# A change to a kernel

A Trainium2 kernel in raw Bass. Each change is traced through the code before it is run; then its result is given, and at the end why.

## The inputs

The reference program's inputs, by name, type and shape:

~~~text
x: float32 [8, 128, 512]
ctx_4096: float32 [8, 128, 512]
mask_BxSxS2_bk0: bool [8, 128, 128]
L0_attn_conv_w: float32 [3, 512, 384]
L0_attn_conv_b: float32 [384]
L0_attn_wq: float32 [128, 16, 64]
L0_attn_bq: float32 [16, 64]
L0_attn_wk: float32 [128, 16, 64]
L0_attn_bk: float32 [16, 64]
L0_attn_wv: float32 [128, 16, 64]
L0_attn_bv: float32 [16, 64]
L0_attn_wo: float32 [16, 64, 128]
L0_attn_bo: float32 [128]
L0_attn_proj_w: float32 [128, 512]
L0_attn_proj_b: float32 [512]
L0_xattn_position_bias: float32 [32, 128, 128]
L0_xattn_ln_weight: float32 [512]
L0_xattn_w_q: float32 [4096, 512]
L0_xattn_w_k: float32 [4096, 512]
L0_xattn_w_v: float32 [4096, 512]
L0_xattn_w_out: float32 [512, 4096]
L0_ffn_A: float32 [8, 16, 512]
L0_ffn_B: float32 [8, 512, 16]
L0_ffn_Wr: float32 [8, 512]
L0_ffn_br: float32 [8]
~~~

## The kernel

This version passes the check below. Parts that the changes do not touch are left out, as marked.

~~~python
from contextlib import ExitStack
import concourse.bass as bass
from concourse import mybir
F32 = mybir.dt.float32
F32R = mybir.dt.float32r
BF16 = mybir.dt.bfloat16
I32 = mybir.dt.int32
U8 = mybir.dt.uint8
ALU = mybir.AluOpType
ACT = mybir.ActivationFunctionType
AX_X = mybir.AxisListType.X
P = 128
B = 8
D = 512
KT = D // P
TOK = B * P
HALF = TOK // 2
HB = B // 2
PAIRS = 8
ITEMS = 2 * PAIRS
XH = 32
GROUP = 4
GROUPS = XH // GROUP
E = 8
R = 16
PROJ_I = 10
# ... lines 27 to 29 left out
EPS = 1e-5
# ... lines 31 to 33 left out
RING = 4
N_CONV = CONV * KT
WO_AT, PROJ_AT, CTX_AT = 6, 8, 9
# ... lines 37 to 42 stand in the diff
    with ExitStack() as ctx:
        def sb(name, shape, dt=F32):
            return ctx.enter_context(nc.sbuf_tensor(name, shape, dt))
        def sem(name):
            return ctx.enter_context(nc.semaphore(name))
        r_a = sb("r_a", [P, 8192], F32R)
        r_x = sb("r_x", [P, 2 * KT * B * PAD], F32R)
# ... lines 50 to 54 left out
        xpad_r = r_x[:, :].rearrange("p (s k b t) -> p s k b t", s=2, k=KT, b=B)
# ... lines 56 to 60 left out
        xt_r = r_x[:, 0:2 * KT * TOK].rearrange("p (s k t) -> p s k t", s=2, k=KT)
# ... lines 62 to 64 left out
        acc = sb("acc", [P, B, D])
        vals = sb("vals", [P, 2, HB, D])
        va = vals[:, :, :, :].rearrange("p u b c -> p (u b c)").rearrange("p (b c) -> p b c", b=HB)
        qt = sb("qt", [P, HALF])
        kt_ = sb("kt", [P, HALF])
        sc = sb("sc", [P, 2, 2, HB, P])
        scb = sc[:, 0, 0, :, :]
        pt = sb("pt", [P, 2, HALF])
        hb = [sc[:, 0, 1, :, :].rearrange("p b k -> p (b k)"), sc[:, 1, 0, :, :].rearrange("p b k -> p (b k)"),
# ... lines 74 to 76 left out
        projb_b, lnw_b = bmrow[:, 0, :], bmrow[:, 1, :]
        maskb = sb("maskb", [P, B, P], BF16)
        mask_u = sb("mask_u", [P, B, P], U8)
        anyv = sb("anyv", [P, B])
# ... lines 81 to 84 left out
        cb = sb("cb", [P, 3])
        bqs, bks, bvs, bos = sb("bqs", [P, PAIRS]), sb("bks", [P, PAIRS]), sb("bvs", [P, PAIRS]), sb("bos", [P, 1])
        aws = sb("aws", [P, KT, P + E])
        bws = sb("bws", [P, D])
        brs = sb("brs", [P, E])
        st = sb("st", [P, B, 6])
        mv = sb("mv", [P, B, 2])
# ... lines 92 to 98 stand in the diff
        scratch = sb("scratch", [P, 1])
        lg = sb("lg", [P, HB, E])
        lmx = sb("lmx", [P, HB])
        lsum = sb("lsum", [P, HB])
        lr = sb("lr", [P, HB])
        scw = sb("scw", [P, HB, E])
        bank = [ctx.enter_context(nc.psum_tensor(f"bank{i}", [P, 512], F32)) for i in range(8)]
        S2, T2, PVB, J0, J1, Y = bank[0:2], bank[2:4], bank[4], bank[5], bank[6], bank[7]
# ... lines 107 to 112 stand in the diff
        cst_ld, mask_ld, lnw_ld = sem("cst_ld"), sem("mask_ld"), sem("lnw_ld")
        w_ld = [sem(f"w_ld{i}") for i in range(RING)]
        pb_ld = [sem(f"pb_ld{h}") for h in range(GROUP)]
        w_hi, w_lo = sem("w_hi"), sem("w_lo")
        tap_ld = [sem(f"tap_ld{t}") for t in range(CONV)]
# ... lines 118 to 125 stand in the diff
        s_mm, s_max, s_exp, s_rcp, s_norm = sem("s_mm"), sem("s_max"), sem("s_exp"), sem("s_rcp"), sem("s_norm")
        t_mm, pt_even, pt_odd, pv_mm, o_hi, o_lo, wo_mm, y_hi, y_lo, pj_mm, pj_add = (
            sem("t_mm"), sem("pt_even"), sem("pt_odd"), sem("pv_mm"), sem("o_hi"), sem("o_lo"), sem("wo_mm"),
            sem("y_hi"), sem("y_lo"), sem("pj_mm"), sem("pj_add"))
        xv_mm, xv_sb, xq_mm, xq_sb, xk_mm, xk_sb = (
            sem("xv_mm"), sem("xv_sb"), sem("xq_mm"), sem("xq_sb"), sem("xk_mm"), sem("xk_sb"))
        xs_mm, xs_max, xs_exp, xs_rcp, xs_norm, bm_rdy = (
            sem("xs_mm"), sem("xs_max"), sem("xs_exp"), sem("xs_rcp"), sem("xs_norm"), sem("bm_rdy"))
        xt_mm, xp_sb, xpv_mm, xo_hi, xo_lo, xo_mm, xo_add = (
            sem("xt_mm"), sem("xp_sb"), sem("xpv_mm"), sem("xo_hi"), sem("xo_lo"), sem("xo_mm"), sem("xo_add"))
# ... lines 136 to 141 stand in the diff
                   va[:, :, :].rearrange("p b c -> p (b c)")[:, 0:KT * CC],
                   va[:, :, :].rearrange("p b c -> p (b c)")[:, KT * CC:2 * KT * CC]]
        tap_r = r_c[:, :].rearrange("p (s t c) -> p s t c", s=2, t=CONV)
        staged = []
        for m, w in enumerate((wq, wk, wv)):
            for s in range(2):
                c = slice(s * D, s * D + D)
# ... lines 149 to 169 left out
        def _(sp):
            def load_static(pos, src, cols):
                if pos >= RING:
                    sp.wait_ge(w_lo, pos - RING + 1)
                dst = ring[:, slot_of(pos), 0:cols]
                if len(src.shape) == 3:
                    dst = dst.rearrange("p (j c) -> p j c", j=src.shape[1])
                sp.dma_start(dst, src).then_inc(w_ld[slot_of(pos)], 16)
            xv_ = x.rearrange("b t d -> t b d")
            sp.dma_start(acc[:, 0:HB, :], xv_[:, 0:HB, :]).then_inc(x_ld[0], 16)
            for t in range(CONV):
                sp.dma_start(tap_raw[t].rearrange("p (k c) -> p k c", k=KT), cw_v[:, t, :, :]).then_inc(tap_ld[t], 16)
            sp.dma_start(acc[:, HB:B, :], xv_[:, HB:B, :]).then_inc(x_ld[1], 16)
# ... lines 183 to 189 left out
            with sp.Fori(0, GROUPS - 1) as g:
                for j in range(PER_GROUP):
                    m, h, _, _ = group_item(j)
                    if m == "q":
                        sp.wait_ge(bm_rdy, 8 * g + 4 + h + 1)
                        sp.dma_start(pb[:, h, :], pos_v((g + 1) * GROUP, h)).then_inc(pb_ld[h], 16)
                    pos = G0 + PER_GROUP + j
                    sp.wait_ge(w_lo, PER_GROUP * g + pos - RING + 1)
                    src = xw[m][bass.ds((g + 1) * GROUP + h, 1), :, :].rearrange("a p c -> (a p) c")
                    sp.dma_start(ring[:, slot_of(pos), :], src).then_inc(w_ld[slot_of(pos)], 16)
            for b in range(B):
                sp.wait_ge(f_add, b + 1)
                sp.dma_start(out[b], acc[:, b, :]).then_inc(out_st, 16)
            sp.wait_ge(out_st, 16 * B)
        @block.gpsimd
        def _(pool):
            def split_hi(pos, dst, cols):
                pool.wait_ge(w_ld[slot_of(pos)], 16 * (pos // RING + 1))
                nc.gpsimd.tensor_copy(dst, ring[:, slot_of(pos), 0:cols]).then_inc(w_hi, 1)
# ... lines 209 to 217 left out
            for p_ in range(WO_AT + 2):
                _, hi, _, cols = staged[p_]
                split_hi(p_, hi, cols)
            pool.wait_ge(cst_ld, 16 * N_CST)
            pool.wait_ge(xn_rdy, B)
            for b in range(B):
                nc.gpsimd.tensor_tensor(acc[:, b, :], acc[:, b, :], projb_b, ALU.add).then_inc(projb_add, 1)
            pool.wait_ge(cv_mm, 6)
            for p_ in range(PROJ_AT, G0):
                _, hi, _, cols = staged[p_]
                split_hi(p_, hi, cols)
            pool.wait_ge(mask_ld, 16)
            nc.gpsimd.tensor_scalar(maskb[:, :, :], mask_u[:, :, :], 1.0, -MASKED, ALU.subtract, ALU.mult)\
                .then_inc(mask_rdy, 1)
            def bias_mask(c, q):
                h, n = q % GROUP, q // GROUP % 2
                pool.wait_ge(pb_ld[h], 16 * c[1] + 16)
                nc.gpsimd.tensor_tensor(bm[:, q % 2, :, :], maskb[:, HB * n:HB * n + HB, :],
                                        pb[:, h, :].unsqueeze(1).broadcast_to((P, HB, P)), ALU.add)\
                    .then_inc(bm_rdy, 1)
            pool.wait_ge(mask_rdy, 1)
            pool.wait_ge(projb_add, B)
# ... lines 240 to 246 stand in the diff
                for q in range(1, 9):
                    c = 8 * g + q
                    if not last or q < 7:
                        pool.wait_ge(xs_max, 4 * c)
                        bias_mask((c + 1, g + (q + 1) // 8), (q + 1) % 8)
            with pool.Fori(0, GROUPS - 1) as g:
                group(g, False)
            group(GROUPS - 1, True)
        @block.scalar
        def _(act):
            def split_hi(pos):
                act.wait_ge(w_ld[slot_of(pos)], 16 * (pos // RING + 1))
                nc.scalar.activation(group_item(pos - G0)[2], ring[:, slot_of(pos), :], ACT.Copy).then_inc(w_hi, 1)
            def tile_hi(b):
                act.wait_ge(tp_mm, b + 1)
                nc.scalar.activation(xpad_r[:, 0, :, b, 1:1 + P],
                                     bank[b % 2][:, :].rearrange("p (k t) -> p k t", k=KT), ACT.Copy)\
                    .then_inc(xt_hi, 1)
            for t in range(CONV):
                act.wait_ge(tap_ld[t], 16)
                nc.scalar.activation(tap_r[:, 0, t, :], tap_raw[t], ACT.Copy).then_inc(tap_hi, 1)
# ... lines 268 to 273 left out
            for dst, src in small:
                act.dma_start(dst, src).then_inc(cst_ld, 16)
            act.dma_start(lnw_b, lnw.partition_broadcast(P)).then_inc(lnw_ld, 16)
            act.dma_start(mask_u[:, :, :], mask.rearrange("b q k -> q b k")).then_inc(mask_ld, 16)
# ... lines 278 to 289 left out
            for j in range(2, 5):
                conv_hi(j)
            def kh_out(i):
# ... lines 293 to 298 stand in the diff
                for e in range(2):
                    if e == 1 and i + 1 < ITEMS:
                        kh_out(i + 1)
# ... lines 302 to 314 stand in the diff
                    nc.scalar.activation(yt_r[:, 0, n * HALF:(n + 1) * HALF], Y[:, :], ACT.Identity,
                                         bias=bos[:, 0:1]).then_inc(y_hi, 1)
                if i == ITEMS:
                    act.wait_ge(xv_mm, 1)
                    nc.scalar.copy(vals[:, 0, 0, :], J0[:, :]).then_inc(xv_sb, 1)
                if 1 <= i <= ITEMS:
                    act.wait_ge(pv_mm, i)
                    p_ = (i - 1) % PAIRS
                    nc.scalar.activation(ot_r[:, (i - 1) % 2, 0, :], PVB[:, :], ACT.Identity,
                                         bias=bvs[:, p_:p_ + 1]).then_inc(o_hi, 1)
                if i % PAIRS == 0 and i < ITEMS:
# ... lines 326 to 362 stand in the diff
                    nc.scalar.copy(qt[:], J0[:, :]).then_inc(xq_sb, 1)
                if back:
                    act.wait_ge(xt_mm, c)
                    nc.scalar.copy(pt[:, 0, :], TX[:, :]).then_inc(xp_sb, 1)
# ... lines 367 to 372 stand in the diff
                if front:
                    for b in range(HB):
                        act.wait_ge(xs_max, 4 * c + b + 1)
                        t = scb[:, b, :]
                        nc.scalar.activation(t, t, ACT.Exp, scale=-1.0, bias=nmx[:, 0, b:b + 1],
                                             accum_out=sums[:, 0, b:b + 1]).then_inc(xs_exp, 1)
                    if front != "last":
                        act.wait_ge(xv_mm, c + 5)
# ... lines 381 to 391 stand in the diff
                act.wait_ge(tp_mm, 2 * B + b + 1)
                nc.scalar.copy(vals[:, 0, b % HB, :], TURN[b][:, :]).then_inc(xt_hi, 1)
            def gates(n):
                act.wait_ge(lg_rdy, n + 1)
                nc.scalar.activation(lg[:, :, :], lg[:, :, :], ACT.Exp).then_inc(lg_exp, 1)
            def turned(n):
# ... lines 398 to 400 left out
                nc.scalar.copy(kt_[:], GT[n][:, :]).then_inc(gt_sb, 1)
# ... lines 402 to 413 left out
        def _(dve):
            done = [0]
            def link(ins):
                done[0] += 1
                ins.then_inc(dve_seq, 1)
                dve.wait_ge(dve_seq, done[0])
# ... lines 420 to 423 left out
            def split_static(a, z):
                for p_ in range(a, z):
                    if p_ < G0:
                        _, hi, lo, cols = staged[p_]
                        split_lo(p_, 0, hi, lo, cols)
                    else:
                        _, _, hi, lo = group_item(p_ - G0)
                        split_lo(p_, 0, hi, lo, D)
            def rsqrt(cols):
                v, r, t = ve[:, cols], rs[:, cols], nt[:, cols]
                link(nc.vector.tensor_scalar(r.bitcast(I32), v.bitcast(I32), 1, None, ALU.logical_shift_right))
                link(nc.vector.tensor_scalar(r.bitcast(I32), r.bitcast(I32), -1.0, float(0x5F3759DF), ALU.mult, ALU.add))
                for _ in range(3):
# ... lines 437 to 449 stand in the diff
                cols = slice(HB * n, HB * n + HB)
                link(nc.vector.tensor_scalar(ve[:, cols], mv[:, cols, 1], EPS, None, ALU.add))
                rsqrt(cols)
# ... lines 453 to 468 stand in the diff
                    .then_inc(tap_lo, 1)
            def conv_rest(j):
                n, m = divmod(j, 3)
                t = slice(n * HALF, (n + 1) * HALF)
                dve.wait_ge(cv_hi, j + 1)
                nc.vector.scalar_tensor_tensor(qkv_r[:, 1, m, t], CB[j][:, :], cb[:, m:m + 1],
                                               qkv_r[:, 0, m, t].bitcast(F32), ALU.add, ALU.subtract)\
# ... lines 476 to 482 stand in the diff
            for b in range(2, HB + 2):
                norm_lo(b - 2)
                if b < HB:
                    norm_tile(b)
# ... lines 487 to 493 stand in the diff
            conv_rest(0)
            norm_lo(4)
            norm_tile(6)
# ... lines 497 to 505 left out
            def qh_out(i):
                dve.wait_ge(qh_mm, i + 1)
                nc.vector.tensor_scalar(qt[:], J0[:, :], bqs[:, i % PAIRS:i % PAIRS + 1], 0.125,
                                        ALU.add, ALU.mult).then_inc(qh_sb, 1)
            def group_rest(a, z):
                split_static(G0 + a, G0 + z)
# ... lines 512 to 521 stand in the diff
                    for k in range(8):
                        e, b = divmod(k, HB)
                        nc.vector.tensor_tensor_reduce(
                            sc[:, i % 2, e, b, :], S2[e][:, b * P:(b + 1) * P], causal[:], -1.0, BIG,
                            ALU.add, ALU.min, nmx[:, i % 2, k:k + 1]).then_inc(s_max, 1)
                if 1 <= i <= ITEMS:
                    dve.wait_ge(t_mm, i)
                    nc.vector.tensor_copy(pt[:, 1, :], T2[1][:, :]).then_inc(pt_odd, 1)
                if i + 1 < ITEMS:
                    qh_out(i + 1)
                if i < ITEMS:
                    for e in range(2):
                        k = slice(4 * e, 4 * e + 4)
                        dve.wait_ge(s_exp, 8 * i + 4 * e + 4)
                        nc.vector.reciprocal(rinv[:, k], sums[:, i % 2, k]).then_inc(s_rcp, 1)
                        dve.wait_ge(s_rcp, 2 * i + e + 1)
                        t = sc[:, i % 2, e, :, :]
                        nc.vector.tensor_tensor(t, t, rinv[:, k].unsqueeze(2).broadcast_to((P, HB, P)), ALU.mult)\
# ... lines 540 to 549 stand in the diff
                    dve.wait_ge(y_hi, n + 1)
                    nc.vector.scalar_tensor_tensor(yt_r[:, 1, t], Y[:, :], bos[:, 0:1],
                                                   yt_r[:, 0, t].bitcast(F32), ALU.add, ALU.subtract)\
                        .then_inc(y_lo, 1)
                if 1 <= i <= ITEMS:
                    p_, u = (i - 1) % PAIRS, (i - 1) % 2
                    dve.wait_ge(o_hi, i)
                    nc.vector.scalar_tensor_tensor(ot_r[:, u, 1, :], PVB[:, :], bvs[:, p_:p_ + 1],
                                                   ot_r[:, u, 0, :].bitcast(F32), ALU.add, ALU.subtract)\
                        .then_inc(o_lo, 1)
                if i % PAIRS == 0 and i < ITEMS:
                    for m in range(1, B, 2):
                        dve.wait_ge(va_mm, i + m + 1)
                        nc.vector.tensor_copy(va[:, m // 2, D:2 * D], J1[:, :]).then_inc(va_odd, 1)
# ... lines 564 to 604 stand in the diff
                    nc.vector.tensor_tensor(r_o[:, 1, :], TX[:, :], r_o[:, 0, :].bitcast(F32), ALU.subtract)\
                        .then_inc(xo_lo, 1)
                if front:
                    n = q // GROUP % 2
                    dve.wait_ge(xs_mm, c + 1)
                    dve.wait_ge(bm_rdy, c + 1)
                    nc.vector.memset(scratch[:], 0.0)
                    for b in range(HB):
                        nc.vector.tensor_tensor_reduce(
                            scb[:, b, :], SX[:, b * P:(b + 1) * P], bm[:, q % 2, b, :], -1.0, BIG,
                            ALU.add, ALU.min, nmx[:, 0, b:b + 1]).then_inc(xs_max, 1)
                    dve.wait_ge(xs_exp, 4 * c + 4)
                    nc.vector.reciprocal(rinv[:, 0:HB], sums[:, 0, 0:HB]).then_inc(xs_rcp, 1)
                    dve.wait_ge(xs_rcp, 2 * c + 1)
                    nc.vector.tensor_tensor(rinv[:, 0:HB], rinv[:, 0:HB], anyv[:, HB * n:HB * n + HB], ALU.mult)\
                        .then_inc(xs_rcp, 1)
                    dve.wait_ge(xs_rcp, 2 * c + 2)
# ... lines 622 to 638 stand in the diff
                    pos = G0 + PER_GROUP + j
                    _, _, hi, low = group_item(j)
                    dve.wait_ge(w_ld[slot_of(pos)], 16 * (pos // RING + 1) + PER_GROUP // RING * 16 * g)
                    nc.vector.tensor_copy(hi, ring[:, slot_of(pos), :]).then_inc(w_hi, 1)
                    split_lo(pos, base, hi, low, D)
                for q in range(1, 9):
# ... lines 645 to 654 left out
                        split("k", h)
                    if q % GROUP == 0:
                        add_out(c, q // GROUP - 1)
# ... lines 658 to 665 stand in the diff
                        dve.wait_ge(tp_mm, 2 * B + j + 1)
                    centre(hb[j], b).then_inc(xn_rdy, 1)
            def route(n):
                dve.wait_ge(ad_mm, n + 1)
                link(nc.vector.tensor_tensor(lg[:, :, :], ROUTE[n][:, 0:HB * E].rearrange("p (b e) -> p b e", b=HB),
                                             brs[:].unsqueeze(1).broadcast_to((P, HB, E)), ALU.add))
                link(nc.vector.tensor_reduce(lmx[:], lg[:, :, :], AX_X, ALU.max))
                nc.vector.tensor_tensor(lg[:, :, :], lg[:, :, :], lmx[:].unsqueeze(2).broadcast_to((P, HB, E)),
                                        ALU.subtract).then_inc(lg_rdy, 1)
                dve.wait_ge(lg_exp, n + 1)
                link(nc.vector.tensor_reduce(lsum[:], lg[:, :, :], AX_X, ALU.add))
                link(nc.vector.reciprocal(lr[:], lsum[:]))
# ... lines 678 to 683 stand in the diff
                    .then_inc(g_rdy, 1)
            def finish(b):
                dve.wait_ge(f_mm, b + 1)
                nc.vector.tensor_tensor(acc[:, b, :], acc[:, b, :], FB[b % HB][:, :], ALU.add).then_inc(f_add, 1)
            for q in range(1, 9):
                c = 8 * (GROUPS - 1) + q
                quarter(c, q, True, q < 8)
                if q == 8:
                    route(0)
# ... lines 693 to 701 stand in the diff
            route(1)
            for b in range(HB, B):
                finish(b)
        @block.tensor
        def _(pe):
            def three(dst, a, w, first=True, last=True):
# ... lines 708 to 710 left out
            def tile_turn(k, src, dst):
                pe.wait_ge(xn_rdy, k + 1)
                for kt in range(KT):
                    ins = nc.tensor.transpose(dst[:, kt * P:(kt + 1) * P], src[:, kt * P:(kt + 1) * P], ident[:])
                ins.then_inc(tp_mm, 1)
            def first_turn(b):
                if b >= 2:
                    pe.wait_ge(xt_lo, b - 1)
                tile_turn(b, pt[:, b % 2, :], bank[b % 2])
            def conv(n, m, j):
                t, kt = divmod(j, KT)
                ins = three(CB[3 * n + m][:, :].rearrange("p (b t) -> p b t", b=HB),
# ... lines 723 to 725 left out
                if j == N_CONV - 1:
                    ins.then_inc(cv_mm, 1)
# ... lines 728 to 730 left out
            pe.wait_ge(xt_lo, HB)
            for m in range(3):
                for j in range(N_CONV):
                    if m == 0 and j % KT == 0:
                        pe.wait_ge(tap_lo, j // KT + 1)
# ... lines 736 to 738 left out
            pe.wait_ge(xt_lo, B)
# ... lines 740 to 742 left out
            def xvalues(dst, b):
                for kt in range(KT):
                    ins = three(dst, lambda s: ct_r[:, s, kt, b * P:(b + 1) * P],
                                lambda s: w_r["v"][:, s, kt, :], kt == 0, kt == KT - 1)
                ins.then_inc(xv_mm, 1)
# ... lines 748 to 761 left out
            for i in range(ITEMS + 2):
                if i < ITEMS:
# ... lines 764 to 767 left out
                    for b in range(HB):
                        for e in range(2):
                            t, h = slice(b * P, (b + 1) * P), slice(64 * e, 64 * e + 64)
                            ins = nc.tensor.matmul(S2[e][:, t], qt[h, t], kt_[h, t], start=True, stop=True)
                    ins.then_inc(s_mm, 1)
                if 1 <= i <= ITEMS:
                    for e in range(2):
                        pe.wait_ge(s_norm, 2 * i - 1 + e)
                        for b in range(HB):
                            ins = nc.tensor.transpose(T2[e][:, b * P:(b + 1) * P], sc[:, (i - 1) % 2, e, b, :], ident[:])
                    ins.then_inc(t_mm, 1)
                if i + 1 < ITEMS:
                    if i in (PROJ_I + 1, PROJ_I + 2):
                        pe.wait_ge(pj_add, 2 * (i - PROJ_I))
# ... lines 782 to 797 left out
                if i == ITEMS:
                    pe.wait_ge(w_lo, G0 + GROUP)
                    xvalues(J0[:, :], 0)
                if 1 <= i <= ITEMS:
                    p_ = (i - 1) % PAIRS
                    pe.wait_ge(pt_even, i)
                    pe.wait_ge(pt_odd, i)
                    for b in range(HB):
                        for e in range(2):
                            ins = nc.tensor.matmul(PVB[64 * e:64 * e + 64, b * P:(b + 1) * P],
                                                   va[:, b, p_ * P + 64 * e:p_ * P + 64 * e + 64],
                                                   pt[:, e, b * P:(b + 1) * P], start=True, stop=True)
                    ins.then_inc(pv_mm, 1)
                if i % PAIRS == 0 and i < ITEMS:
                    n = i // PAIRS
                    for m in range(B):
# ... lines 814 to 818 left out
                        three((J0, J1)[m % 2][:, :], lambda s: qkv_r[:, s, 2, b * P:(b + 1) * P],
                              lambda s: wqkv_r[:, s, 2, m % 2 * D:(m % 2 + 1) * D]).then_inc(va_mm, 1)
                if i == ITEMS:
                    xvalues(J1[:, :], 1)
                if i in (PROJ_I, PROJ_I + 1):
                    if i == PROJ_I:
                        pe.wait_ge(y_lo, 1)
                        pe.wait_ge(w_lo, PROJ_AT + 1)
# ... lines 827 to 836 stand in the diff
            def xproj(dst, m, h, n):
                src = xt_r if m == "q" else ct_r
                for kt in range(KT):
                    ins = three(dst, lambda s: w_r[m][:, s, h, kt * P:(kt + 1) * P],
                                lambda s: src[:, s, kt, n * HALF:(n + 1) * HALF], kt == 0, kt == KT - 1)
                return ins
            def quarter(g, q, back, front):
# ... lines 844 to 847 left out
                if front:
# ... lines 849 to 852 left out
                    if front == "last" and q == 7:
                        pe.wait_ge(xt_hi, 2 * B + 2)
                    xproj(J0[:, :], "q", h, n).then_inc(xq_mm, 1)
                if back:
                    pe.wait_ge(xs_norm, c)
                    for b in range(HB):
                        ins = nc.tensor.transpose(TX[:, b * P:(b + 1) * P], scb[:, b, :], ident[:])
                    ins.then_inc(xt_mm, 1)
                if front:
# ... lines 862 to 868 stand in the diff
                    for b in range(HB):
                        t = slice(b * P, (b + 1) * P)
                        ins = nc.tensor.matmul(TX[:, t], vals[:, np_, b, hp * P:(hp + 1) * P], pt[:, 0, t],
                                               start=True, stop=True)
                    ins.then_inc(xpv_mm, 1)
                if front:
                    pe.wait_ge(xq_sb, c + 1)
                    pe.wait_ge(xk_sb, c + 1)
                    for b in range(HB):
                        t = slice(b * P, (b + 1) * P)
                        ins = nc.tensor.matmul(SX[:, t], qt[:, t], kt_[:, t], start=True, stop=True)
                    ins.then_inc(xs_mm, 1)
                    if front != "last":
                        if q == GROUP:
                            pe.wait_ge(w_lo, at + PER_GROUP + GROUP)
                        xvalues(J0[:, :], HB * (1 - n) + h)
# ... lines 885 to 926 stand in the diff
                ins.then_inc(ad_mm, 1)
            def combine(n):
                pe.wait_ge(g_rdy, n + 1)
                for j in range(HB):
                    ins = nc.tensor.transpose(GT[n][:, j * P:(j + 1) * P], bmrow[:, n, j * P:(j + 1) * P], ident[:])
                ins.then_inc(gt_mm, 1)
# ... lines 933 to 938 left out
            for q in range(1, 9):
                quarter(GROUPS - 1, q, True, False if q == 8 else "last" if q >= GROUP else True)
            combine(0)
            for b in range(HB, B):
# ... lines 943 to 950 stand in the diff
    import numpy as _np
    import concourse.bacc as _bacc
    from concourse import mybir as _mybir
# ... lines 954 to 989 left out
~~~

## The check

Each version is built for the chip and then run in the instruction-level simulator with its race detector on. The run must end, and the outputs must be finite and agree with the reference within bounds. A version can fail by a data race, a semaphore race, a deadlock, NaN or inf, wrong values, a read of memory that it has not written, or a refusal by the build. The simulator fills memory that was never written with NaN and refuses most reads of bytes that still belong to an earlier tile.

## Change 1, to the kernel above

~~~diff
--- before.py
+++ after.py
@@ -37,6 +37,7 @@
 G0 = CTX_AT + 2 * KT
 PER_GROUP = 4 * GROUP
 SLOT = {"v": [0, 1, 2, 3], "q": [4, 6, 9, 12], "k": [5, 7, 10, 13], "o": [8, 11, 14, 15]}
+FIRST_SPLITS = [(6, 9), (9, 11), (11, 13), (13, 16)]
 ORDER = sorted((i, m, h) for m, s in SLOT.items() for h, i in enumerate(s))
 def decoder_layer(nc, x, ctx_t, mask, conv_w, conv_b, wq, wk, wv, bq, bk, bv, wo, bo, proj_w, proj_b,
                   pos, lnw, xq, xk, xv, xo, aw, bw, br, out):
@@ -92,7 +93,7 @@
         ve = sb("ve", [P, B])
         rs = sb("rs", [P, B])
         nt = sb("nt", [P, B])
-        msq = sb("msq", [P, B])
+        r1, mr, u1 = sb("r1", [P, B]), sb("mr", [P, B]), sb("u1", [P, B])
         nmx = sb("nmx", [P, 2, 8])
         sums = sb("sums", [P, 2, 8])
         rinv = sb("rinv", [P, 8])
@@ -107,6 +108,7 @@
         OB, SX, TX = bank[0:4], bank[4], bank[7]
         CB = [bank[2], bank[3], bank[4], bank[0], bank[1], bank[7]]
         LOW, ROUTE, GT, FB = [J0, bank[2]], [J1, bank[3]], [bank[4], bank[0]], [J0, J1, bank[7], bank[4]]
+        XB = [bank[0], bank[1], bank[0], bank[1]] + bank[0:4]
         TURN = [J0, J1] * 2 + [bank[0], bank[1]] * 2
         PJ = [J0, J1, J0, J1, bank[2], bank[3], bank[4], bank[7]]
         x_ld = [sem(f"x_ld{n}") for n in range(2)]
@@ -118,8 +120,8 @@
         tap_hi, tap_lo = sem("tap_hi"), sem("tap_lo")
         id_rdy, cz_rdy, pads_rdy, projb_add, mask_rdy, any_rdy = (
             sem("id_rdy"), sem("cz_rdy"), sem("pads_rdy"), sem("projb_add"), sem("mask_rdy"), sem("any_rdy"))
-        xn_rdy, tp_mm, xt_hi, xt_lo, h_rdy, sq_rdy = (
-            sem("xn_rdy"), sem("tp_mm"), sem("xt_hi"), sem("xt_lo"), sem("h_rdy"), sem("sq_rdy"))
+        xn_rdy, tp_mm, xt_hi, xt_lo, h_rdy, st_rdy = (
+            sem("xn_rdy"), sem("tp_mm"), sem("xt_hi"), sem("xt_lo"), sem("h_rdy"), sem("st_rdy"))
         cv_mm, cv_hi, cv_lo = sem("cv_mm"), sem("cv_hi"), sem("cv_lo")
         qh_mm, kh_mm, qh_sb, kh_sb = sem("qh_mm"), sem("kh_mm"), sem("qh_sb"), sem("kh_sb")
         va_mm, va_even, va_odd = sem("va_mm"), sem("va_even"), sem("va_odd")
@@ -136,6 +138,7 @@
         ad_mm, lg_rdy, lg_exp, g_rdy, gt_mm, gt_sb, f_mm, f_add, out_st = (
             sem("ad_mm"), sem("lg_rdy"), sem("lg_exp"), sem("g_rdy"), sem("gt_mm"), sem("gt_sb"), sem("f_mm"),
             sem("f_add"), sem("out_st"))
+        low_mm = sem("low_mm")
         dve_seq = sem("dve_seq")
         cw_v = conv_w.rearrange("t (k p) c -> p t k c", p=P)
         tap_raw = [sc[:, :, :, :, :].rearrange("p u e b k -> p (u e b k)")[:, 0:KT * CC],
@@ -240,7 +243,8 @@
             bias_mask((0, 0), 0)
             for b in range(B):
                 pool.wait_ge(h_rdy, b + 1)
-                nc.gpsimd.tensor_tensor(acc[:, b, :], acc[:, b, :], hb[b % HB], ALU.add).then_inc(xo_add, 1)
+                nc.gpsimd.tensor_scalar(acc[:, b, :], acc[:, b, :], r1[:, b:b + 1], mr[:, b:b + 1],
+                                        ALU.mult, ALU.subtract).then_inc(xo_add, 1)
             pool.wait_ge(xn_rdy, 2 * B)
             bias_mask((1, 0), 1)
             def group(g, last):
@@ -293,6 +297,9 @@
                 act.wait_ge(kh_mm, i + 1)
                 nc.scalar.activation(kt_[:], J1[:, :], ACT.Identity, bias=bks[:, i % PAIRS:i % PAIRS + 1])\
                     .then_inc(kh_sb, 1)
+            def pt_out(i):
+                act.wait_ge(t_mm, i)
+                nc.scalar.copy(pt[:, 0, :], T2[0][:, :]).then_inc(pt_even, 1)
             kh_out(0)
             conv_hi(5)
             for i in range(ITEMS + 2):
@@ -302,13 +309,14 @@
                     if i < ITEMS:
                         for b in range(HB):
                             k = 4 * e + b
+                            if k == 2 and i >= 1:
+                                pt_out(i)
                             act.wait_ge(s_max, 8 * i + k + 1)
                             t = sc[:, i % 2, e, b, :]
                             nc.scalar.activation(t, t, ACT.Exp, scale=-1.0, bias=nmx[:, i % 2, k:k + 1],
                                                  accum_out=sums[:, i % 2, k:k + 1]).then_inc(s_exp, 1)
-                    if e == 0 and 1 <= i <= ITEMS:
-                        act.wait_ge(t_mm, i)
-                        nc.scalar.copy(pt[:, 0, :], T2[0][:, :]).then_inc(pt_even, 1)
+                    elif i == ITEMS and e == 0:
+                        pt_out(i)
                 if i - 2 in (PAIRS - 1, ITEMS - 1):
                     n = (i - 2) // PAIRS
                     act.wait_ge(wo_mm, i - 1)
@@ -326,37 +334,30 @@
                     for m in range(0, B, 2):
                         act.wait_ge(va_mm, i + m + 1)
                         nc.scalar.copy(va[:, m // 2, 0:D], J0[:, :]).then_inc(va_even, 1)
-                if i == ITEMS - 1:
+                if i in (ITEMS - 2, ITEMS - 1):
                     act.wait_ge(kh_mm, ITEMS)
-                    for s in range(GROUP):
-                        split_hi(G0 + s)
+                    for s in range(2):
+                        split_hi(G0 + 2 * (i - ITEMS + 2) + s)
             def value(b):
                 act.wait_ge(xv_mm, b + 1)
                 nc.scalar.copy(vals[:, 0, b, :], (J0, J1)[b % 2][:, :]).then_inc(xv_sb, 1)
-            def square(b):
-                act.wait_ge(h_rdy, b + 1)
-                nc.scalar.activation(xt_r[:, 0, :, b * P:(b + 1) * P],
-                                     hb[b % HB].rearrange("p (k t) -> p k t", k=KT), ACT.Square,
-                                     accum_out=msq[:, b:b + 1]).then_inc(sq_rdy, 1)
             def xtile_hi(b):
                 act.wait_ge(tp_mm, B + b + 1)
                 nc.scalar.activation(xt_r[:, 0, :, b * P:(b + 1) * P],
-                                     bank[b % 2][:, :].rearrange("p (k t) -> p k t", k=KT), ACT.Copy)\
+                                     XB[b][:, :].rearrange("p (k t) -> p k t", k=KT), ACT.Copy)\
                     .then_inc(xt_hi, 1)
             def first_quarters_split(a, z):
                 act.wait_ge(wo_mm, ITEMS)
                 for j in range(a, z):
                     split_hi(G0 + j)
             value(1)
-            for b in range(HB):
-                square(b)
+            first_quarters_split(4, 6)
+            xtile_hi(0)
+            xtile_hi(1)
             value(2)
+            xtile_hi(2)
+            xtile_hi(3)
             value(3)
-            first_quarters_split(4, 6)
-            for b in range(HB):
-                xtile_hi(b)
-            for b in range(HB, B):
-                square(b)
             def quarter(c, q, back, front):
                 if front:
                     act.wait_ge(xq_mm, c + 1)
@@ -367,6 +368,9 @@
                 if front:
                     act.wait_ge(xk_mm, c + 1)
                     nc.scalar.copy(kt_[:], J1[:, :]).then_inc(xk_sb, 1)
+                if isinstance(c, int) and c == 1:
+                    for b in range(HB, B):
+                        xtile_hi(b)
                 if back:
                     act.wait_ge(xpv_mm, c)
                     nc.scalar.activation(r_o[:, 0, :], TX[:, :], ACT.Copy).then_inc(xo_hi, 1)
@@ -381,11 +385,12 @@
                         u = (q // GROUP + 1) % 2
                         nc.scalar.copy(vals[:, u, q % GROUP, :], J0[:, :]).then_inc(xv_sb, 1)
             quarter(0, 0, False, True)
-            first_quarters_split(6, 9)
-            for b in range(HB, B):
-                xtile_hi(b)
-            first_quarters_split(9, PER_GROUP)
-            with act.Fori(0, GROUPS - 1) as g:
+            first_quarters_split(*FIRST_SPLITS[0])
+            for q in range(1, 9):
+                quarter(q, q, True, True)
+                if q < GROUP:
+                    first_quarters_split(*FIRST_SPLITS[q])
+            with act.Fori(1, GROUPS - 1) as g:
                 for q in range(1, 9):
                     quarter(8 * g + q, q, True, True)
             def atile(b):
@@ -437,13 +442,10 @@
                     link(nc.vector.tensor_tensor(t, r, r, ALU.mult))
                     link(nc.vector.scalar_tensor_tensor(t, t, -0.5, v, ALU.mult, ALU.mult))
                     link(nc.vector.scalar_tensor_tensor(r, t, 1.5, r, ALU.add, ALU.mult))
-            def sums_of(n):
-                for b in range(HB * n, HB * n + HB):
-                    ins = nc.vector.bn_stats(st[:, b, :], acc[:, b, :])
-                return ins
-            def moments(n, stats=True):
-                if stats:
-                    link(sums_of(n))
+            def stats(b):
+                nc.vector.bn_stats(st[:, b, :], acc[:, b, :]).then_inc(st_rdy, 1)
+            def moments(n, turn=1):
+                dve.wait_ge(st_rdy, B * turn + HB * (n + 1))
                 for b in range(HB * n, HB * n + HB):
                     ins = nc.vector.bn_aggr(mv[:, b, :], st[:, b, :])
                 link(ins)
@@ -453,16 +455,16 @@
             def centre(dst, b):
                 return nc.vector.tensor_scalar(dst, acc[:, b, :], mv[:, b, 0:1], rs[:, b:b + 1],
                                                ALU.subtract, ALU.mult)
-            def tile_lo(k, dst, hi):
+            def tile_lo(k, dst, hi, src):
                 dve.wait_ge(xt_hi, k + 1)
-                src = bank[k % 2][:, :].rearrange("p (k t) -> p k t", k=KT)
+                src = src[:, :].rearrange("p (k t) -> p k t", k=KT)
                 nc.vector.tensor_tensor(dst, src, hi.bitcast(F32), ALU.subtract).then_inc(xt_lo, 1)
             def norm_tile(b):
                 if b >= 2:
                     dve.wait_ge(tp_mm, b - 1)
                 centre(pt[:, b % 2, :], b).then_inc(xn_rdy, 1)
             def norm_lo(b):
-                tile_lo(b, xpad_r[:, 1, :, b, 1:1 + P], xpad_r[:, 0, :, b, 1:1 + P])
+                tile_lo(b, xpad_r[:, 1, :, b, 1:1 + P], xpad_r[:, 0, :, b, 1:1 + P], bank[b % 2])
             def tap_rest(t):
                 dve.wait_ge(tap_hi, t + 1)
                 nc.vector.tensor_tensor(tap_r[:, 1, t, :], tap_raw[t], tap_r[:, 0, t, :].bitcast(F32), ALU.subtract)\
@@ -476,7 +478,9 @@
                     .then_inc(cv_lo, 1)
             dve.wait_ge(pads_rdy, 1)
             dve.wait_ge(x_ld[0], 16)
-            moments(0)
+            for b in range(HB):
+                stats(b)
+            moments(0, 0)
             norm_tile(0)
             norm_tile(1)
             tap_rest(0)
@@ -487,7 +491,9 @@
             tap_rest(1)
             tap_rest(2)
             dve.wait_ge(x_ld[1], 16)
-            moments(1)
+            for b in range(HB, B):
+                stats(b)
+            moments(1, 0)
             norm_tile(4)
             norm_tile(5)
             dve.wait_ge(cst_ld, 16 * N_CST)
@@ -512,10 +518,39 @@
             def project_add(b):
                 dve.wait_ge(pj_mm, b + 1)
                 nc.vector.tensor_tensor(acc[:, b, :], acc[:, b, :], PJ[b][:, :], ALU.add).then_inc(pj_add, 1)
+            def rms(n):
+                cols = slice(HB * n, HB * n + HB)
+                v, r = mv[:, cols, 1], rs[:, cols]
+                nc.vector.tensor_scalar(r1[:, cols], r, 1.0, None, ALU.add)
+                nc.vector.tensor_tensor(mr[:, cols], mv[:, cols, 0], r, ALU.mult)
+                link(nc.vector.tensor_tensor(u1[:, cols], r, r, ALU.mult))
+                link(nc.vector.tensor_tensor(ve[:, cols], u1[:, cols], v, ALU.mult))
+                link(nc.vector.tensor_scalar(ve[:, cols], ve[:, cols], EPS, None, ALU.add))
+                link(nc.vector.tensor_copy(u1[:, cols], r))
+                rsqrt(cols)
+                link(nc.vector.tensor_tensor(u1[:, cols], u1[:, cols], r, ALU.mult))
+            def row_out(b):
+                j = b % HB
+                if b == 3:
+                    dve.wait_ge(pv_mm, ITEMS)
+                if b == 0:
+                    dve.wait_ge(lnw_ld, 16)
+                if b >= HB:
+                    dve.wait_ge(tp_mm, B + j + 1)
+                nc.vector.tensor_scalar(hb[j], acc[:, b, :], mv[:, b, 0:1], u1[:, b:b + 1],
+                                        ALU.subtract, ALU.mult).then_inc(h_rdy, 1)
+                dve.wait_ge(h_rdy, b + 1)
+                nc.vector.tensor_tensor(hb[j], hb[j], lnw_b, ALU.mult).then_inc(xn_rdy, 1)
+            def xtile_rest(b):
+                t = slice(b * P, (b + 1) * P)
+                tile_lo(B + b, xt_r[:, 1, :, t], xt_r[:, 0, :, t], XB[b])
             qh_out(0)
             conv_rest(5)
             dve.wait_ge(id_rdy, 2)
             dve.wait_ge(projb_add, B)
+            dve.wait_ge(mask_ld, 16)
+            nc.vector.tensor_reduce(anyv[:], mask_u[:, :, :], AX_X, ALU.max).then_inc(any_rdy, 1)
+            dve.wait_ge(any_rdy, 1)
             for i in range(ITEMS + 2):
                 if i < ITEMS:
                     dve.wait_ge(s_mm, i + 1)
@@ -540,10 +575,14 @@
                             .then_inc(s_norm, 1)
                         if e == 0 and 1 <= i <= G0 - PROJ_AT:
                             split_static(PROJ_AT + i - 1, PROJ_AT + i)
+                        if PROJ_I + 2 <= i < PROJ_I + 4:
+                            row = 2 * (i - PROJ_I - 2) + e
+                            dve.wait_ge(pj_add, row + 1)
+                            stats(row)
+                        if i == ITEMS - 1:
+                            group_rest(e, e + 1)
                 if i == ITEMS:
-                    moments(0, stats=False)
-                    for j in range(HB - 1):
-                        centre(hb[j], j).then_inc(h_rdy, 1)
+                    moments(0)
                 if i - 2 in (PAIRS - 1, ITEMS - 1):
                     n = (i - 2) // PAIRS
                     t = slice(n * HALF, (n + 1) * HALF)
@@ -564,41 +603,23 @@
                 if i in (PROJ_I, PROJ_I + 1):
                     project_add(2 * (i - PROJ_I))
                     project_add(2 * (i - PROJ_I) + 1)
-                if i == PROJ_I + 3:
-                    dve.wait_ge(pj_add, HB)
-                    link(sums_of(0))
                 if i == ITEMS - 1:
-                    group_rest(0, GROUP)
+                    group_rest(2, GROUP)
                 if i == ITEMS:
-                    centre(hb[3], 3).then_inc(h_rdy, 1)
+                    rms(0)
+                    row_out(0)
+                    row_out(1)
+                    xtile_rest(0)
+                    row_out(2)
+                    xtile_rest(1)
+                    row_out(3)
+            group_rest(4, 6)
+            xtile_rest(2)
+            xtile_rest(3)
             for b in range(HB, B):
                 project_add(b)
-            dve.wait_ge(pj_add, B)
-            dve.wait_ge(lnw_ld, 16)
-            def scale_rows(n):
-                cols = slice(HB * n, HB * n + HB)
-                dve.wait_ge(sq_rdy, HB * (n + 1))
-                link(nc.vector.tensor_scalar(ve[:, cols], msq[:, cols], 1.0 / D, EPS, ALU.mult, ALU.add))
-                rsqrt(cols)
-                for j in range(HB):
-                    b = HB * n + j
-                    dve.wait_ge(xo_add, b + 1)
-                    nc.vector.scalar_tensor_tensor(hb[j], hb[j], rs[:, b:b + 1], lnw_b,
-                                                   ALU.mult, ALU.mult).then_inc(xn_rdy, 1)
-            def xtile_rest(b):
-                t = slice(b * P, (b + 1) * P)
-                tile_lo(B + b, xt_r[:, 1, :, t], xt_r[:, 0, :, t])
-            scale_rows(0)
-            for b in range(HB):
-                xtile_rest(b)
-            group_rest(4, 6)
-            moments(1)
-            for j in range(HB):
-                dve.wait_ge(tp_mm, B + j + 1)
-                centre(hb[j], HB + j).then_inc(h_rdy, 1)
-            dve.wait_ge(mask_ld, 16)
-            nc.vector.tensor_reduce(anyv[:], mask_u[:, :, :], AX_X, ALU.max).then_inc(any_rdy, 1)
-            dve.wait_ge(any_rdy, 1)
+                dve.wait_ge(pj_add, b + 1)
+                stats(b)
             def quarter(c, q, back, front):
                 if back:
                     dve.wait_ge(xo_hi, c)
@@ -622,17 +643,18 @@
                     nc.vector.tensor_tensor(scb, scb, rinv[:, 0:HB].unsqueeze(2).broadcast_to((P, HB, P)), ALU.mult)\
                         .then_inc(xs_norm, 1)
             def add_out(c, n):
-                dve.wait_ge(xo_mm, c)
+                last = isinstance(c, int) and c > XH * 2 - 8
+                if not last or n == 0:
+                    dve.wait_ge(xo_mm, c)
                 for b in range(HB):
+                    if last and n == 1:
+                        dve.wait_ge(xo_mm, c + b)
                     a = acc[:, HB * n + b, :]
                     nc.vector.tensor_tensor(a, a, OB[b][:, :], ALU.add).then_inc(xo_add, 1)
-            quarter(0, 0, False, True)
-            group_rest(6, 9)
-            scale_rows(1)
-            for b in range(HB, B):
-                xtile_rest(b)
-            group_rest(9, PER_GROUP)
-            with dve.Fori(0, GROUPS - 1) as g:
+                    if last:
+                        dve.wait_ge(xo_add, B * GROUPS + HB * n + b + 1)
+                        stats(HB * n + b)
+            def group(g):
                 base = PER_GROUP * g
                 def split(m, s):
                     j = SLOT[m][s]
@@ -658,8 +680,21 @@
                     if 5 <= q:
                         dve.wait_ge(xo_mm, c)
                         split("o", h - 1)
+                    if isinstance(g, int) and q < GROUP:
+                        group_rest(*FIRST_SPLITS[q])
+            moments(1)
+            quarter(0, 0, False, True)
+            rms(1)
+            group_rest(*FIRST_SPLITS[0])
+            for b in range(HB, B):
+                row_out(b)
+            for b in range(HB, B):
+                xtile_rest(b)
+            group(0)
+            with dve.Fori(1, GROUPS - 1) as g:
+                group(g)
             def centre_half(n):
-                moments(n)
+                moments(n, 2)
                 for j in range(HB):
                     b = HB * n + j
                     if n:
@@ -678,6 +713,7 @@
                 link(nc.vector.tensor_scalar(lr[:], lr[:], 2.0 * E, None, ALU.mult))
                 link(nc.vector.tensor_tensor(scw[:, :, :], lg[:, :, :], lr[:].unsqueeze(2).broadcast_to((P, HB, E)),
                                              ALU.mult))
+                dve.wait_ge(low_mm, n + 1)
                 gates = scw[:, :, :].rearrange("p b e -> p (b e)").unsqueeze(2).broadcast_to((P, HB * E, R))
                 nc.vector.tensor_tensor(bmrow[:, n, :].rearrange("p (m r) -> p m r", r=R),
                                         LOW[n][:, :].rearrange("p (m r) -> p m r", r=R), gates, ALU.mult)\
@@ -693,9 +729,7 @@
                 if q % GROUP == 0:
                     add_out(c, q // GROUP - 1)
                 if q == 5:
-                    dve.wait_ge(xo_add, B * GROUPS + HB)
                     centre_half(0)
-            dve.wait_ge(xo_add, B + B * GROUPS)
             centre_half(1)
             for b in range(HB):
                 finish(b)
@@ -827,10 +861,17 @@
                     for m in range(2):
                         pe.wait_ge((qh_sb, kh_sb)[m], i + 2)
                         project(2 * (i - PROJ_I) + m)
+            def second_turn(b):
+                tile_turn(B + b, hb[b % HB], XB[b])
             pe.wait_ge(xv_sb, 1)
             xvalues(J0[:, :], 2)
+            second_turn(0)
+            second_turn(1)
             pe.wait_ge(xv_sb, 2)
             xvalues(J1[:, :], 3)
+            for b in (2, 3):
+                pe.wait_ge(xt_lo, B + b - 1)
+                second_turn(b)
             pe.wait_ge(y_lo, 2)
             for b in range(HB, B):
                 project(b)
@@ -862,7 +903,11 @@
                     if n == 0:
                         pe.wait_ge(w_lo, at + SLOT["k"][h] + 1)
                     xproj(J1[:, :], "k", h, n).then_inc(xk_mm, 1)
+                if isinstance(c, int) and c == 1:
+                    for b in range(HB, B):
+                        second_turn(b)
                 if back and not front:
+                    router(0)
                     low_rank(0)
                 if back:
                     pe.wait_ge(xp_sb, c)
@@ -885,42 +930,38 @@
                     elif q in (6, 7):
                         adapter_turn(2 * q - 12)
                         adapter_turn(2 * q - 11)
-                if back and not front:
-                    router(0)
                 if back:
                     if q <= GROUP:
                         pe.wait_ge(w_lo, at + SLOT["o"][hp] + 1)
                     if hp == 0:
                         pe.wait_ge(xo_add, B * g + B + HB * (q // GROUP))
+                    if isinstance(c, int) and c == 1:
+                        pe.wait_ge(xt_lo, 2 * B)
                     pe.wait_ge(xo_lo, c)
                     for b in range(HB):
                         ins = three(OB[b][:, :], lambda s: r_o[:, s, b * P:(b + 1) * P],
                                     lambda s: w_r["o"][:, s, hp, :], hp == 0, hp == GROUP - 1)
-                    ins.then_inc(xo_mm, 1)
-            def second_turn(b):
-                if b % HB >= 2:
-                    pe.wait_ge(xt_lo, B + b - 1)
-                tile_turn(B + b, hb[b % HB], bank[b % 2])
-            for b in range(HB):
-                second_turn(b)
+                        if b == HB - 1 or not front:
+                            ins.then_inc(xo_mm, 1)
             pe.wait_ge(xt_lo, B + HB)
             pe.wait_ge(pj_add, B)
             quarter(0, 0, False, True)
-            for b in range(HB, B):
-                second_turn(b)
-            with pe.Fori(0, GROUPS - 1) as g:
+            for q in range(1, 9):
+                quarter(0, q, True, True)
+            with pe.Fori(1, GROUPS - 1) as g:
                 for q in range(1, 9):
                     quarter(g, q, True, True)
             def adapter_turn(b):
                 tile_turn(2 * B + b, hb[b % HB], TURN[b])
             def low_rank(n):
-                pe.wait_ge(xt_hi, 2 * B + HB * (n + 1))
                 for j in range(HB):
                     for kt in range(KT):
-                        nc.tensor.matmul(LOW[n][:, j * P:(j + 1) * P], vals[:, 0, j, kt * P:(kt + 1) * P],
-                                         aws[:, kt, 0:P], start=kt == 0, stop=kt == KT - 1)
+                        ins = nc.tensor.matmul(LOW[n][:, j * P:(j + 1) * P], vals[:, 0, j, kt * P:(kt + 1) * P],
+                                               aws[:, kt, 0:P], start=kt == 0, stop=kt == KT - 1)
+                ins.then_inc(low_mm, 1)
             def router(n):
                 for j in range(HB):
+                    pe.wait_ge(xt_hi, 2 * B + HB * n + j + 1)
                     for kt in range(KT):
                         ins = nc.tensor.matmul(ROUTE[n][:, j * E:(j + 1) * E], vals[:, 0, j, kt * P:(kt + 1) * P],
                                                aws[:, kt, P:P + E], start=kt == 0, stop=kt == KT - 1)
@@ -943,8 +984,8 @@
                 if b >= HB + 2:
                     pe.wait_ge(xt_hi, 2 * B + b - 1)
                 adapter_turn(b)
+            router(1)
             low_rank(1)
-            router(1)
             combine(1)
 N_CST = 9
 def kernel(**inputs):
~~~

### Trace

1. Hunks in order.
- FIRST_SPLITS: (6,9),(9,11),(11,13),(13,16).
- msq becomes r1, mr, u1. XB = banks 0,1,0,1,0,1,2,3. sq_rdy becomes st_rdy, and low_mm is new.
- Pool: the row add becomes `tensor_scalar` with r1, mr.
- ACT: pt_out moves into the exp loop, ring splits start at i=14, squares are removed, xtile_hi reads XB, xtile_hi(4..7) sits in quarter 1, group 0 is unrolled.
- DVE: stats per row, rms, row_out, early anyv, early xtile_rest, add_out with per-row waits in the last group, a low_mm wait in route.
- PE: second_turn moves ahead of project(4..7) and into quarter 1, xo_mm goes up per row at the last quarter, router(0) now comes before low_rank(0), its xt_hi wait is per row, low_rank's wait is gone.

2. Pool operands. `nc.gpsimd.tensor_scalar(acc..., r1, mr, ALU.mult, ALU.subtract)` gives x(1+r) - mean·r, which is x+h. All operands are in SBUF. In rms, r1 and mr are written before the linked operations, and Pool waits h_rdy b+1, raised by row_out's first operation, which is also the one that reads acc. This orders both the scalars and the overwrite.

3. Arithmetic of rms: ve = r²v + EPS, u1 = old r, rs is overwritten by rsqrt, u1 = r·r'. row_out gives (x-mean)·u1·lnw. That matches the removed square and scale_rows path. Each dependent step is linked or waits h_rdy.

4. st_rdy counts: the first pass gives 8, with waits 4 and 8. Rows 0..3 at i=12,13 (e=0,1) give 12, rows 4..7 give 16, with waits 8+4=12 and 8+8=16. The last group gives 20 and 24, with waits 16+4 and 16+8. They agree.

5. pt_out at k==2. Could pt[:,0] still be read by PE? ACT waited pv_mm i-1 in iteration i-1 for o_hi. t_mm i needs s_norm of item i-1, issued one DVE iteration before, so no cycle. For i=16 the `elif` issues it once.

6. Early ring splits. ACT at i=14 waits kh_mm 16, raised by PE in its own i=14. DVE's group_rest(0,1) and (1,2) sit at i=15, e=0 and 1. ACT's i=14 tail asks for nothing of DVE's i=15. Position 21 needs w_lo 18, which group_rest(0,1) gives. No cycle.

7. The tiles of the first half.
- PE does xvalues(J0,2), turns 0 and 1 into banks 0 and 1, waits xv_sb 2, does xvalues(J1,3), waits xt_lo 9 and turn 2 into bank 0, waits xt_lo 10 and turn 3 into bank 1.
- ACT does value(1), split(4,6), xtile_hi(0), (1), value(2), xtile_hi(2), (3), value(3).
- DVE does row_out(0), (1), xtile_rest(0), row_out(2), xtile_rest(1), row_out(3).
- xtile_rest(0) needs xt_hi 9, which needs xn_rdy 9 and wo_mm 16. wo_mm 16 rests on o_lo 16, issued earlier in DVE's i=16. It progresses.
- xt_r[:,1] is now written before project(4..7). Whether yt_r lies in r_x stands in omitted lines, so this stays undecided.

8. Quarter 1. PE turns 4..7 into banks 0..3. Banks 0,1 were freed by xt_lo 12, banks 2,3 by pj_add 8, both waited before quarter 0. OB is written after xt_lo 16. DVE does row_out(4..7), xtile_rest(4..7), then group(0); ACT does xtile_hi(4..7) after its kt_ copy. row_out(4) waits tp_mm 9, already reached. PE's xq for q=1 needs ring position 6 and its output weights position 8; group_rest(6,9) covers both. No cycle.

9. xo_mm: after c=63 it is 63, then c=64 raises it to 64,65,66,67. add_out waits c+b, the same four values. At c=60 a single wait of 60 holds. xo_add before the last group is 8+56=64; the stats waits are 65..72. A middle group, with c an expression in g, takes the non-last branch. Clean.

10. End of the last group on PE. At q=6: adapter_turn(0) into J0, (1) into J1. At q=7, `pe.wait_ge(xt_hi, 2 * B + 2)` before xproj, later adapter_turn(2) into TURN[2]=J0 and adapter_turn(3) into TURN[3]=J1. ACT reads them by `nc.scalar.copy(vals[:, 0, b % HB, :], TURN[b][:, :])`, raising xt_hi to 19 and 20.

11. At q=8, with front false: PE waits xs_norm 64, does the TX transposes, then router(0). Its j=0 waits xt_hi 2·8+0+0+1 = 17 and writes ROUTE[0] = J1, columns 0:8. Does anything show that ACT's copy of turn 3 out of J1 has ended? xt_hi 17 was already met at q=7, where 18 was waited. Turn 3's reader is marked only by xt_hi 20, waited first at j=3.

12. Could xs_norm 64 imply that copy? It comes from DVE's c=63 work, which waits xs_exp 256, raised by ACT inside quarter(63). ACT's quarter is printed and has no atile call. The atile calls stand in omitted lines, but atile(3) needs tp_mm 20, which PE issues at q=7 after xs_mm, which itself needs ACT's xq_sb and xk_sb of quarter(63). So atile(3) cannot precede quarter(63) without deadlock, and must follow its exps. xs_norm 64 therefore does not cover it. PE's omitted lines 844-847 cannot be read.

13. Before the change, low_rank(0) came first with `xt_hi >= 2B + 4`, writing J0, and router followed in queue order; that wait covered J1 too. The removed wait took this cover with it. The PE write to J1 is now unordered with ACT's read of J1, on the same bank and all quadrants. The Trainium skill's PSUM page says two engines on one bank and quadrant collide, with wrong reads, even for disjoint columns. Here the columns overlap as well.

14. Other halves. low_rank(0) writes J0 after router's j=3 waited 20, so J0 is safe. router(1) writes bank 3 while TURN[4..7] are banks 0 and 1: no shared bank. In route, low_mm n+1 covers LOW before the gates product.

15. Weighing: counts and waits elsewhere close, and no cycle was found. The certain fault on the printed lines is router(0), j=0, writing J1 after only xt_hi 17 while ACT's turn 3 copy needs 20. A possible yt_r overlap in step 7 would also be a data race. The forecast is that the race detector reports a data race on PSUM bank J1.

Verdict before the run: it fails with a data race (chance of passing: 12 in 100).

### Result

The version deadlocked.

~~~text
DeadlockException: Deadlock detected!
simulate(): machine quiescent with 52 timeline(s) still parked — deadlock:
  core 0 I-2320: parked on SemWait { wait: SyncWait { sync_type: semaphore, id: 173, ant_name: Some("xo_hi"), wait_mode: sem_ge_imm, wait_value: Some(3), wait_reg: None }, receive_overhead_ns: 7 }
  core 0 I-392: parked on SemWait { wait: SyncWait { sync_type: semaphore, id: 165, ant_name: Some("xs_max"), wait_mode: sem_ge_reg, wait_value: None, wait_reg: Some("Pool_tmp_389") }, receive_overhead_ns: 8 }
  core 0 I-4468: parked on SemWait { wait: SyncWait { sync_type: semaphore, id: 114, ant_name: Some("w_lo"), wait_mode: sem_ge_imm, wait_value: Some(31), wait_reg: None }, receive_overhead_ns: 29 }
~~~

## Trying a fix

DVE's `dve.wait_ge(xo_hi, c)` stands at c=3; Pool waits on `xs_max`; the third parked line is PE's `w_lo` 31, from `at + SLOT["k"][h] + 1` = 17 + 13 + 1 in quarter 3. Other parked timelines are not printed. PE cannot raise `xk_mm` 4, so ACT stops before `xo_hi` 3 and DVE never leaves quarter 3. `FIRST_SPLITS` sets this off: (11, 13) ends at position 12, and 13 comes in (13, 16), after that quarter. The repair must split 13 before quarter 3; the shared table moves both engines alike. Quarters 1 and 2 have their query and key weights; output weights are waited for after `xs_mm`. Separately, step 11's fault remains: half 0 of `router` needs `xt_hi` 20 before its first write to J1.

~~~diff
--- before.py
+++ after.py
@@ -38,5 +38,5 @@
 PER_GROUP = 4 * GROUP
 SLOT = {"v": [0, 1, 2, 3], "q": [4, 6, 9, 12], "k": [5, 7, 10, 13], "o": [8, 11, 14, 15]}
-FIRST_SPLITS = [(6, 9), (9, 11), (11, 13), (13, 16)]
+FIRST_SPLITS = [(6, 9), (9, 11), (11, 14), (14, 16)]
 ORDER = sorted((i, m, h) for m, s in SLOT.items() for h, i in enumerate(s))
 def decoder_layer(nc, x, ctx_t, mask, conv_w, conv_b, wq, wk, wv, bq, bk, bv, wo, bo, proj_w, proj_b,
@@ -961,4 +961,6 @@
                 ins.then_inc(low_mm, 1)
             def router(n):
+                if n == 0:
+                    pe.wait_ge(xt_hi, 2 * B + HB)
                 for j in range(HB):
                     pe.wait_ge(xt_hi, 2 * B + HB * n + j + 1)
~~~

Position 13 is now split after quarter 2, so `w_lo` reaches 31 and PE can issue the key projection. Positions 14 and 15 follow quarter 3, whose DVE work needs only `xs_mm`, raised before the output-weight wait. The `xt_hi` 20 wait restores the old cover of J1 and cannot close a new cycle, since `low_rank` waited for it there before. The left-out splits of the next group, and races hidden by the early stop, remain the main risks. Chance of passing: 77 in 100.

The patched version passed the check.

The run ended, and the check found no race and no wrong value; the patched version was not run on a chip. The patch cures the hang. It gives up the per-row start of `router(0)`; no run tested the added `xt_hi` wait alone. The forecast's "needs only `xs_mm`" is false: `dve.wait_ge(xo_hi, c)`, `bm_rdy` and `xs_exp` also stand there, none behind that quarter's output-weight wait.

## Why change 1 failed

The deciding rule is that each engine meets its waits in program order, so a split placed after a quarter cannot feed a wait on which that same quarter depends. It comes from the code and the message. Before the change, `group_rest(9, PER_GROUP)` ahead of the loop protected these lines. A chip would hang too: the Trainium skill's architecture page describes one instruction stream per engine, joined only by semaphores.

The trace in hindsight. Step 8 stopped too early. What it says of quarter 1, "`group_rest(6,9)` covers both. No cycle.", holds there, but no step checked the later entries of `FIRST_SPLITS`. It also left out that quarter's k slot 7, which is covered. Setting `SLOT` beside the splits shows it: the projections of quarter 2 need 9 and 10, given by (9,11); those of quarter 3 need 12 and 13, but (11,13) ends at 12. Quarter 2's output weights also need slot 11, which is split only after DVE's own quarter 2; the printed part of that quarter waits for nothing behind PE's wait for slot 11, and the run got past it. The false sentence is step 15's, that "counts and waits elsewhere close", and with it the forecast that the run would end in a data race; both rest on this gap.

Step 6 picked position 21, which ACT does not split at i = 14 or 15; those trips take 17 to 20, whose loads need `w_lo` 14 to 17. Its conclusion stands.

The fault of steps 10 to 13, `router(0)` writing J1 after `xt_hi` 17 while turn 3's copy raises 20, is likely real, but it comes later than the hang, and no run reached it without the added wait. The patched version does not have it: `pe.wait_ge(xt_hi, 2 * B + HB)` makes `router(0)` wait for 20.

To carry over. When a bulk split of weights is spread over unrolled quarters, tabulate for every quarter the highest slot its matmuls wait for against the last slot split before it. Do this through the last entry of the split list. A slot split later than that is still safe if none of the waits that either splitting engine meets before the split depends on work behind the matmul engine's wait for that slot, as with slots 11 and 14 here.
